# A change to a kernel

A Trainium2 kernel in raw Bass for eight cores. Each change is traced through the code before it is run; then its result is given, and at the end why.

## The inputs

From the reference program:

~~~python
kernel_name = 'mk_prb_d1_jaxref_2048_d7b596'
def setup_inputs(seed: int = 0):
    np.random.seed(seed)
    _w = jnp.asarray
    def _L0_attn_setup():
        import jax, jax.numpy as jnp
        import numpy as np
        B, S, D = (2, 2048, 2048)
        N_HEADS, N_KV_HEADS = (16, 4)
        HEAD_DIM = D // N_HEADS
        def _apply_rope(xh, positions):
            Dh = xh.shape[-1]
            half = Dh // 2
            freqs = 1.0 / 10000.0 ** (jnp.arange(half, dtype=jnp.float32) / half)
            angles = positions[:, None].astype(jnp.float32) * freqs[None, :]
            cos, sin = (jnp.cos(angles), jnp.sin(angles))
            xp = xh.reshape(*xh.shape[:-1], half, 2)
            x0, x1 = (xp[..., 0], xp[..., 1])
            r0 = x0 * cos - x1 * sin
            r1 = x0 * sin + x1 * cos
            return jnp.stack([r0, r1], axis=-1).reshape(xh.shape)
        key = jax.random.key(seed)
        ks = jax.random.split(key, 5)
        x = jax.random.normal(ks[0], (B, S, D), dtype=jnp.float32)
        W_q = jax.random.normal(ks[1], (D, D), dtype=jnp.float32) * 0.02
        W_k = jax.random.normal(ks[2], (D, N_KV_HEADS * HEAD_DIM), dtype=jnp.float32) * 0.02
        W_v = jax.random.normal(ks[3], (D, N_KV_HEADS * HEAD_DIM), dtype=jnp.float32) * 0.02
        W_o = jax.random.normal(ks[4], (D, D), dtype=jnp.float32) * 0.02
        return {'x': x, 'W_q': W_q, 'W_k': W_k, 'W_v': W_v, 'W_o': W_o}
    _L0_attn_in = _L0_attn_setup()
    def _L0_ffn_setup():
        import jax, jax.numpy as jnp
        import numpy as np
        HIDDEN = 2048
        INTER = 8192
        B, S = (4, 1024)
        def _qmatmul(x, w_int8, scale):
            y = jnp.einsum('bsh,ho->bso', x, w_int8.astype(x.dtype))
            return y * scale
        key = jax.random.key(seed)
        ks = jax.random.split(key, 7)
        x = jax.random.normal(ks[0], (B, S, HIDDEN), dtype=jnp.float32)
        w_gate = jax.random.randint(ks[1], (HIDDEN, INTER), -128, 128, dtype=jnp.int32).astype(jnp.int8)
        w_up = jax.random.randint(ks[2], (HIDDEN, INTER), -128, 128, dtype=jnp.int32).astype(jnp.int8)
        w_down = jax.random.randint(ks[3], (INTER, HIDDEN), -128, 128, dtype=jnp.int32).astype(jnp.int8)
        s_gate = jax.random.uniform(ks[4], (INTER,), dtype=jnp.float32) * 0.02 + 0.001
        s_up = jax.random.uniform(ks[5], (INTER,), dtype=jnp.float32) * 0.02 + 0.001
        s_down = jax.random.uniform(ks[6], (HIDDEN,), dtype=jnp.float32) * 0.02 + 0.001
        return {'x': x, 'w_gate': w_gate, 'w_up': w_up, 'w_down': w_down, 's_gate': s_gate, 's_up': s_up, 's_down': s_down}
    _L0_ffn_in = _L0_ffn_setup()
    _d = {
        "L0_attn_x": _L0_attn_in["x"],
        "L0_attn_W_q": _L0_attn_in["W_q"],
        "L0_attn_W_k": _L0_attn_in["W_k"],
        "L0_attn_W_v": _L0_attn_in["W_v"],
        "L0_attn_W_o": _L0_attn_in["W_o"],
        "L0_ffn_w_gate": _L0_ffn_in["w_gate"],
        "L0_ffn_w_up": _L0_ffn_in["w_up"],
        "L0_ffn_w_down": _L0_ffn_in["w_down"],
        "L0_ffn_s_gate": _L0_ffn_in["s_gate"],
        "L0_ffn_s_up": _L0_ffn_in["s_up"],
        "L0_ffn_s_down": _L0_ffn_in["s_down"],
    }
    _x0 = _d["L0_attn_x"]
    _d["L0_attn_x"] = jax.random.normal(jax.random.fold_in(jax.random.key(seed), 1), (8, 2048, 2048), dtype=_x0.dtype)
    del _x0
    return _d
~~~

## The kernel

This version passes the check below. Parts that the changes do not touch are left out, as marked.

~~~python
import contextlib
import math
import numpy as np
import concourse.bass as bass
import concourse.mybir as mybir
from concourse.bass_utils import run_bass_kernel_spmd
F32 = mybir.dt.float32
BF16 = mybir.dt.bfloat16
I8 = mybir.dt.int8
AF = mybir.ActivationFunctionType
ALU = mybir.AluOpType
AX = mybir.AxisListType
S = 2048
D = 2048
H = 16
G = 4
DC = 16
HB = 8
NT = 4
TS = 512
# ... lines 21 to 31 stand in the diff
        self.h = h
        self.n = 0
def build_program():
    nc = bass.Bass("TRN2", target_bir_lowering=False)
    dt = nc.dram_tensor
    x_nat = dt("x_nat", [S, D], F32, kind="ExternalInput").ap()
    xTd = dt("xT", [D, S], F32, kind="ExternalInput").ap()
    wqd = dt("wq", [H, 128, DC, 128], F32, kind="ExternalInput").ap()
# ... lines 40 to 48 stand in the diff
    cosd = dt("cosT", [128, S], F32, kind="ExternalInput").ap()
    sind = dt("sinT", [128, S], F32, kind="ExternalInput").ap()
    idd = dt("ident", [128, 128], F32, kind="ExternalInput").ap()
    outd = dt("outT", [D, S], F32, kind="ExternalOutput").ap()
    xscr = dt("xn_scr", [2, 128, DC, TS], BF16).ap()
    qscr = dt("q_scr", [H, NT, 128, TS], BF16).ap()
# ... lines 55 to 61 stand in the diff
        for tok in tokens:
            if tok is None:
                continue
            sem, val = tok
            if val > 0 and waited[eng].get(id(sem), 0) < val:
                waited[eng][id(sem)] = val
                streams[eng].append(lambda e, h=sem.h, v=val: e.wait_ge(h, v))
    stack = contextlib.ExitStack()
    with stack:
        mksem = lambda name: Sem(stack.enter_context(nc.semaphore(name)))
        done_by = {"t": mksem("s_t"), "v": mksem("s_v"), "s": mksem("s_s"), "g": mksem("s_g")}
        def op(eng, build):
            sem = done_by[eng]
            sem.n += 1
            streams[eng].append(lambda e, b=build, h=sem.h: b(e).then_inc(h, 1))
            return (sem, sem.n)
        def dma(eng, lane, build):
            lane.n += 16
            streams[eng].append(lambda e, b=build, h=lane.h: b(e).then_inc(h, 16))
            return (lane, lane.n)
        def mm(out, lhsT, rhs, start, stop):
            streams["t"].append(lambda t, o=out, l=lhsT, r=rhs, a=start, z=stop: t.matmul(
                o, l, r, start=a, stop=z, skip_group_check=True))
        def mm_last(out, lhsT, rhs, start, stop):
            return op("t", lambda t, o=out, l=lhsT, r=rhs, a=start, z=stop: t.matmul(
                o, l, r, start=a, stop=z, skip_group_check=True))
        top = [nc.sbuf_base + 31 & ~31]
        def place(name, shape, dtype, offset=None):
            size = 4 if dtype == F32 else 2
            for n in shape[1:]:
                size *= n
            if offset is None:
                offset = top[0]
                top[0] += size + 31 & ~31
            return nc.alloc_sbuf_tensor_at(name, shape, dtype, offset=offset)
# ... lines 97 to 100 left out
        KB = 1024
        ones = place("ones", [128, 128], BF16)
        sgh = place("sgh", [128, IC], F32)
        sgu = place("sgu", [128, IC], F32)
        sd_sb = place("sd_sb", [128, DC], F32)
        isq_sb = place("isq_sb", [128, 1], F32)
# ... lines 107 to 114 stand in the diff
        a_sm = region(14 * KB)
        a_ring = region(28 * KB)
        assert top[0] <= nc.sbuf_usable_end, (top[0], nc.sbuf_usable_end)
        ring = [place("ring%d" % i, [128, DC, 128], BF16, a_ring + 4 * KB * i) for i in range(RING)]
        wab = [place("wab%d" % i, [128, 7, HB, 128], BF16, a_ring + 14 * KB * i) for i in range(2)]
# ... lines 120 to 143 left out
        qmaxs = small("qmaxs", [128, G, H // G, NT])
        st6 = [small("st6_%d" % i, [128, 4, 6]) for i in range(2)]
        mv = [small("mv%d" % i, [128, 2, 2]) for i in range(2)]
# ... lines 147 to 176 stand in the diff
        l_wv = mksem("l_wv")
        l_cs = lanes("cs", NT)
        l_kst = lanes("kst", 2)
        l_vst = lanes("vst", 2)
        l_spill = lanes("spill", 2)
        l_xop = mksem("l_xop")
# ... lines 183 to 193 stand in the diff
                self.loaded, self.used = [], []
            def request(self, n):
                while len(self.loaded) <= min(n, len(self.sources) - 1):
                    k = len(self.loaded)
                    i = (self.first + k) % RING
                    wait("g", *([self.used[k - RING]] if k >= RING else self.gates[i]))
                    self.loaded.append(dma("g", l_ring[i], lambda g, d=ring[i], s=self.sources[k]: g.dma_start(
                        d[:], s)))
            def take(self, n):
                wait("t", self.loaded[n])
                return ring[(self.first + n) % RING]
            def release(self, n, done):
# ... lines 206 to 242 stand in the diff
        id_loaded = dma("g", l_id, lambda g: g.dma_start(ident[:], idd))
        wait("s", consts)
# ... lines 245 to 258 left out
        proj = Blocks([wkd[g] for g in range(G)] + [wqd[h] for h in range(H)], 1, [[]] * RING)
# ... lines 260 to 299 left out
        def ln_transpose(i, halves):
            t, sub = i // 4, i % 4
            wait("t", rows_ready[i])
            for half in range(2):
# ... lines 304 to 311 left out
                dst = xn[t][:, half * 8:half * 8 + 8, sub * 128:sub * 128 + 128]
# ... lines 313 to 322 left out
        spilled = [None, None]
        m_free = [None]
        av_free = [None]
        s_free = [None, None]
        with contextlib.ExitStack() as pro:
# ... lines 328 to 337 left out
            def norms(left):
                while len(behind) > left:
                    squared, k, dst = behind.pop(0)
                    wait("t", squared, m_free[0])
                    summed = mm_last(ps_m[:], ones[:], sqb[k][:], True, True)
                    sq_free[k] = summed
                    wait("v", summed)
                    m_free[0] = op("v", lambda v, d=dst: v.reduce_max(d, ps_m[:], axis=AX.X))
            def rotated(n, t, dst, biggest, between=()):
# ... lines 347 to 363 left out
                wait("s", freed, sq_free[r])
# ... lines 365 to 367 left out
                wait("g", freed, st_free[r])
# ... lines 369 to 372 left out
            def v_rows(t, sub, between=()):
                vb, tc = sub % 2, 4 * t + sub
                wait("t", wv_loaded, s_free[vb])
# ... lines 376 to 384 left out
                wait("y", s_free[vb])
# ... lines 386 to 413 left out
            stage = lambda t, j: (lambda: ln_stage(t, j))
# ... lines 415 to 433 left out
            for dst, src in ((sg_sb, sgd), (su_sb, sud), (sd_sb, sdd)):
                scales = dma("y", l_const, lambda y, d=dst, s=src: y.dma_start(d[:], s))
            groups = [(keys, 1, k) for k in range(4)] + [(v_rows, t, k) for t in (0, 1) for k in range(4)]
            groups += [(what, t, k) for t in (2, 3) for what in (keys, v_rows) for k in range(4)]
            for n, (what, t, k) in enumerate(groups):
# ... lines 439 to 442 left out
                if n == 11:
                    wait("g", x_loaded[15])
                    proj.request(RING - 1)
            wait("v", scales)
            op("v", lambda v: v.tensor_scalar_mul(sgh[:], sg_sb[:], 0.5))
# ... lines 448 to 457 stand in the diff
                    (XP7, xn[0], HB, xn[1], HB, ALU.add)]
            for h in range(H):
# ... lines 460 to 465 left out
                if h % 2 and sums:
                    slot, one, d1, two, d2, how = sums.pop(0)
                    xop_ready.append(op("v", lambda v, s=slot, a=one, i=d1, b=two, k=d2, f=how: v.tensor_tensor(
# ... lines 469 to 485 stand in the diff
                norms(0)
                wait("v", m_free[0])
                kmax_ready = op("v", lambda v: v.reduce_max(kmax[:], kmaxs[:], axis=AX.X))
                wait("v", kmax_ready)
                for g in range(G):
                    bias_ready = op("v", lambda v, g=g: v.tensor_scalar(
                        bias[:, g], qmaxs[:, g], kmax[:, g:g + 1], NEG_CBOUND, ALU.add, ALU.mult))
                wait("s", bias_ready)
# ... lines 494 to 513 stand in the diff
                done = mm_last(ps_f[bank][:], w[:, slot, HB - 1, :], X[:, x, HB - 1, :], False, stop)
                due, later[:] = later[:], []
                for f in due:
                    f()
                return done
            def on_u(build):
# ... lines 520 to 528 stand in the diff
                        th[k][:], src[:], AF.Tanh, scale=sgh[:, ic:ic + 1]))
                    def close():
                        wait("v", ready, tanh)
                        th_ready[k] = op("v", lambda v: v.scalar_tensor_tensor(
# ... lines 533 to 560 stand in the diff
                def freed(tok):
                    f_free[bank] = [tok]
# ... lines 563 to 629 stand in the diff
        ao_free = [None, None]
        hl_free = [None]
        acc_free = [None, None]
        exp_used = [[], [], [], []]
        def attention(p):
            kv_ready = [None] * G
            qr_ready = [None, None]
            def load_kv(g):
                b = g % 2
                wait("y", *kv_free[b])
# ... lines 640 to 650 left out
            def weigh():
# ... lines 652 to 655 left out
                if i == 0:
                    wait("t", av_free[0])
# ... lines 658 to 672 left out
            def total(c):
                wait("t", c["parts"], m_free[0])
# ... lines 675 to 677 left out
            def invert(c, half):
                wait("v", hl_free[0])
                cols = slice(half * 256, half * 256 + 256)
                c["inverse"] = op("v", lambda v: v.reciprocal(ps_m[:, cols], ps_m[:, cols]))
            def normalise(c):
# ... lines 683 to 687 left out
                ao_free[j % 2] = dma("y", l_ao[j % 2], lambda y: y.dma_start(ascr[t, :, h, :], ao[j % 2][:]))
            ending = {2: split, 4: total, 5: lambda c: invert(c, 1), 6: normalise}
# ... lines 690 to 696 stand in the diff
                    wait("t", qr_ready[j % 2], kv_ready[g])
                    mm(ps_s[:, 0, :], kr[b][:, 256 * i:256 * i + 128], q[:], True, True)
                    done = mm_last(ps_s[:, 1, :], kr[b][:, 256 * i + 128:256 * i + 256], q[:], True, True)
                    wait("s", done, *exp_used[k])
# ... lines 701 to 712 left out
                    else:
                        eng = "v" if i < 4 else "g"
                        wait(eng, e, *((first_e, acc_free[j % 2]) if i == 1 else (summed,)))
                        one = expT[:, (k + 3) % 4, :] if i == 1 else acc[:]
                        summed = op(eng, lambda x, d=acc, o=one, kk=k: x.tensor_add(d[:], o, expT[:, kk, :]))
# ... lines 718 to 720 left out
                    if i == 7:
                        wait("g", summed)
                        summed = op("g", lambda x, d=acc: x.tensor_add(d[:, 0:TS], d[:, 0:TS], d[:, TS:]))
# ... lines 724 to 732 left out
                    yield
            closing = dict(pending, av=evacuate(weigh()))
            yield
# ... lines 736 to 889 stand in the diff
            @block_.tensor
            def _(t):
# ... lines 892 to 894 left out
            def _(v):
# ... lines 896 to 898 left out
            def _(s):
# ... lines 900 to 902 left out
            def _(g):
# ... lines 904 to 906 left out
            def _(y):
# ... lines 908 to 910 left out
def _host_layouts(W_q, W_k, W_v, W_o, wg, wu, wd, s_gate, s_up, s_down):
# ... lines 912 to 915 left out
    m["wq"] = np.ascontiguousarray(
        W_q[:, perm_q].reshape(DC, 128, H, 128).transpose(2, 1, 0, 3))
    m["wk"] = np.ascontiguousarray(
        W_k[:, perm_k].reshape(DC, 128, G, 128).transpose(2, 1, 0, 3))
# ... lines 920 to 932 stand in the diff
    idx = np.arange(64, dtype=np.float64)
    freqs = 1.0 / 10000.0 ** (idx / 64.0)
    ang = freqs[:, None] * np.arange(S, dtype=np.float64)[None, :]
# ... lines 936 to 961 left out
~~~

## The check

Each version is built for the chip and then run in the instruction-level simulator with its race detector on. The run must end, and the outputs must be finite and agree with the reference within bounds. A version can fail by a data race, a semaphore race, a deadlock, NaN or inf, wrong values, a read of memory that it has not written, or a refusal by the build. The simulator fills memory that was never written with NaN and refuses most reads of bytes that still belong to an earlier tile.

## Change 1, to the kernel above

~~~diff
--- before.py
+++ after.py
@@ -21,11 +21,14 @@
 IC = 64
 NP = 2
 RING = 7
+CH = 4
+UNITS = 96
 LEAD = 56
+TAIL = 112
 STEPS = 261
 NEG_CBOUND = -1.02 / (2.0 * math.sqrt(128.0))
 INV_SQRT_HD = 1.0 / math.sqrt(128.0)
-W11, W22, WS5, WS2, WS6, WS7, WS1 = range(7)
+W11, W22, WS2, WS5, WS6, WS7, WS1 = range(7)
 X11, X22, XP1, XM3, XM4, XP6, XP7 = range(7)
 class Sem:
     def __init__(self, h):
@@ -40,9 +43,9 @@
     wkd = dt("wk", [G, 128, DC, 128], F32, kind="ExternalInput").ap()
     wvd = dt("wv", [128, DC, 512], F32, kind="ExternalInput").ap()
     wod = dt("wo", [DC, 128, DC, 128], F32, kind="ExternalInput").ap()
-    wgd = dt("wg8", [IC // 2, 128, 4, HB, 128], I8, kind="ExternalInput").ap()
-    wud = dt("wu8", [IC // 2, 128, 4, HB, 128], I8, kind="ExternalInput").ap()
-    wdd = dt("wd8", [DC, 4, 128, DC, 128], I8, kind="ExternalInput").ap()
+    wgd = dt("wg8", [IC // 2, 128, 6, HB, 128], I8, kind="ExternalInput").ap()
+    wud = dt("wu8", [IC // 2, 128, 6, HB, 128], I8, kind="ExternalInput").ap()
+    wdd = dt("wd8", [CH * HB, 128, 6, HB, 128], I8, kind="ExternalInput").ap()
     sgd = dt("sg", [128, IC], F32, kind="ExternalInput").ap()
     sud = dt("su", [128, IC], F32, kind="ExternalInput").ap()
     sdd = dt("sd", [128, DC], F32, kind="ExternalInput").ap()
@@ -55,7 +58,6 @@
     kscr = dt("k_scr", [G, 128, S], BF16).ap()
     vscr = dt("v_scr", [128, G, DC, 128], BF16).ap()
     ascr = dt("a_scr", [NT, 128, H, TS], BF16).ap()
-    fscr = dt("f_scr", [NP, 128, IC, TS], BF16).ap()
     streams = {"t": [], "v": [], "s": [], "g": [], "y": []}
     waited = {k: {} for k in streams}
     def wait(eng, *tokens):
@@ -107,8 +109,7 @@
         kmaxs = place("kmaxs", [128, G, NT], F32)
         kmax = place("kmax", [128, G], F32)
         bias = place("bias", [128, G, H // G, NT], F32)
-        qr = [place("qr%d" % i, [128, TS], BF16) for i in range(2)]
-        fst = [place("fst%d" % i, [128, TS], BF16) for i in range(2)]
+        ost_2 = place("ost2", [128, 2, TS], F32)
         a_r = [region(64 * KB), region(64 * KB)]
         a_kv = region(16 * KB)
         a_et = region(16 * KB)
@@ -147,30 +148,29 @@
         std = [small("std%d" % i, [128, 2]) for i in range(2)]
         rstd = [small("rstd%d" % i, [128, 2]) for i in range(2)]
         nmr = [small("nmr%d" % i, [128, 2]) for i in range(2)]
-        xop = [place("xop%d" % p, [128, 7, HB, TS], BF16, a_r[p]) for p in range(NP)]
-        m2c = [place("m2c%d" % p, [128, TS], F32, a_r[p] + 56 * KB) for p in range(NP)]
-        usum = [place("usum%d" % p, [128, TS], F32, a_r[p] + 58 * KB) for p in range(NP)]
-        fuse_a = [place("fuse_a%d" % p, [128, IC, TS], BF16, a_r[1 - p]) for p in range(NP)]
+        xop = place("xop", [128, 7, HB, TS], BF16, a_r[0])
+        m2c = place("m2c", [128, TS], F32, a_r[0] + 56 * KB)
+        usum = place("usum", [128, TS], F32, a_r[0] + 58 * KB)
+        qr = [place("qr%d" % i, [128, TS], BF16, a_r[0] + 60 * KB + KB * i) for i in range(2)]
+        fop = place("fop", [128, 7, HB, TS], BF16, a_r[1])
+        ost = [place("ost%d" % i, [128, 2, TS], F32, a_r[1] + 56 * KB + 4 * KB * i) for i in range(2)] + [ost_2]
         kr = [place("kr%d" % i, [128, S], BF16, a_kv + 4 * KB * i) for i in range(2)]
         vt = [place("vt%d" % i, [128, DC, 128], BF16, a_kv + 8 * KB + 4 * KB * i) for i in range(2)]
         expT = place("expT", [128, 4, 2 * TS], BF16, a_et)
         th = [place("th%d" % i, [128, TS], F32, a_et + 8 * KB + 2 * KB * i) for i in range(4)]
         acc_0 = place("acc_0", [128, 2 * TS], F32, a_sm)
-        acc_1 = [place("acc_1%d" % p, [128, 2 * TS], F32, a_r[p] + 60 * KB) for p in range(NP)]
+        acc_1 = place("acc_1", [128, 2 * TS], F32, a_sm + 4 * KB)
         hi = place("hi", [128, TS], BF16, a_sm + 8 * KB)
         lo = place("lo", [128, TS], BF16, a_sm + 9 * KB)
         av_sb = place("av_sb", [128, TS], F32, a_sm + 10 * KB)
         ao = [place("ao%d" % i, [128, TS], BF16, a_sm + 12 * KB + KB * i) for i in range(2)]
-        fuse_b = [place("fuse_b%d" % p, [128, IC, TS], BF16, a_r[p]) for p in range(NP)]
         att = [place("att0", [128, H, TS], BF16, a_kv), place("att1", [128, H, TS], BF16, a_et)]
-        xT_sb = [place("xT_sb%d" % i, [128, TS], F32, a_sm + 2 * KB * i) for i in range(2)]
-        out_sb = [place("out_sb%d" % i, [128, TS], F32, a_sm + 4 * KB + 2 * KB * i) for i in range(2)]
         ps_s = stack.enter_context(nc.psum_tensor("ps_s", [128, 2, 512], F32))
         ps_av = stack.enter_context(nc.psum_tensor("ps_av", [128, 512], F32))
         ps_m = stack.enter_context(nc.psum_tensor("ps_m", [128, 512], F32))
         lanes = lambda name, n: [mksem("l_%s%d" % (name, i)) for i in range(n)]
         l_ring = lanes("ring", RING)
-        l_w = [lanes("wa", 3), lanes("wb", 3)]
+        l_w = [lanes("wa", 2), lanes("wb", 2)]
         l_x = lanes("x", 4)
         l_const = mksem("l_const")
         l_id = mksem("l_id")
@@ -183,11 +183,9 @@
         l_kv = lanes("kv", 2)
         l_qr = lanes("qr", 2)
         l_ao = lanes("ao", 2)
-        l_fst = lanes("fst", 2)
-        l_fb = lanes("fb", 4)
         l_att = lanes("att", 2)
-        l_xT = lanes("xT", 2)
-        l_out = lanes("out", 2)
+        l_init = mksem("l_init")
+        l_out = lanes("out", 3)
         class Blocks:
             def __init__(self, sources, first, gates):
                 self.sources, self.first, self.gates = sources, first, gates
@@ -206,37 +204,36 @@
                 assert n == len(self.used)
                 self.used.append(done)
                 self.request(n + RING)
+        units = []
+        for c in range(CH):
+            for i in range(c * HB, c * HB + HB):
+                units += [("gate", i)] * (i == 0 or i % HB > 0) + [("up", i)]
+            units += [("gate", c * HB + HB)] * (c + 1 < CH) + [("down", c * HB + j) for j in range(HB)]
+        assert len(units) == UNITS
+        quarters = {"gate": wgd, "up": wud, "down": wdd}
         w_free = [[None] * 4, [None] * 4]
         w_ready = [[None] * 4, [None] * 4]
-        PLAIN, SUM52, SUM67, DIFF = range(4)
+        PLAIN, CROSS, SUM67, DIFF = range(4)
+        first_set = [0]
+        def set_of(u):
+            return (u + first_set[0]) % 2
         def load_operands(u, k):
-            s, src = u % 2, (wud if u % 2 else wgd)[u // 2]
-            slot, first = {PLAIN: (W11, src[:, 0:4:3]), SUM52: (WS5, src[:, 0:4:2]), SUM67: (WS6, src[:, 0:2])}[k]
-            wait("g", w_free[s][k])
-            w_ready[s][k] = dma("g", l_w[s][k], lambda g: g.dma_start(wab[s][:, slot:slot + 2], first))
-        def add_operands(u, k):
-            s, src = u % 2, (wud if u % 2 else wgd)[u // 2]
-            slot, second = {SUM52: (WS5, src[:, 1:4:2]), SUM67: (WS6, src[:, 2:4])}[k]
-            wait("g", w_ready[s][k])
-            w_ready[s][k] = dma("g", l_w[s][k], lambda g: g.dma_start(
-                wab[s][:, slot:slot + 2], second, accum_op=ALU.add))
-        def subtract_operands(u):
-            s = u % 2
-            wait("v", w_ready[s][PLAIN], w_free[s][DIFF])
-            w_ready[s][DIFF] = op("v", lambda v: v.tensor_sub(wab[s][:, WS1], wab[s][:, W11], wab[s][:, W22]))
-        def free_after(used):
-            w_free[0][:] = used[-7:-3]
-            w_free[1][:] = used[-3:] + used[-1:]
-        def first_operands(stage):
-            if stage == 0:
-                for k in (PLAIN, SUM52, SUM67):
-                    load_operands(0, k)
-            elif stage == 1:
-                for k in (SUM52, SUM67):
-                    add_operands(0, k)
-            else:
-                for k in (PLAIN, SUM52, SUM67):
-                    load_operands(1, k)
+            s, (kind, i) = set_of(u), units[u]
+            src = quarters[kind][i][:, 2 * k:2 * k + 2]
+            wait("g", w_free[s][k], w_ready[s][SUM67])
+            w_ready[s][k] = dma("g", l_w[s][k], lambda g: g.dma_start(wab[s][:, 2 * k:2 * k + 2], src))
+        def sum_operands(u):
+            s = set_of(u)
+            w = wab[s]
+            wait("v", w_ready[s][PLAIN], w_ready[s][CROSS], w_free[s][SUM67])
+            w_ready[s][SUM67] = op("v", lambda v: v.tensor_add(w[:, WS6:WS7 + 1], w[:, W11:W22 + 1], w[:, WS2:WS5 + 1]))
+            wait("v", w_free[s][DIFF])
+            w_ready[s][DIFF] = op("v", lambda v: v.tensor_sub(w[:, WS1], w[:, W11], w[:, W22]))
+        def add_operands(u):
+            s, (kind, i) = set_of(u), units[u]
+            wait("g", w_ready[s][SUM67])
+            w_ready[s][CROSS] = dma("g", l_w[s][CROSS], lambda g: g.dma_start(
+                wab[s][:, WS2:WS5 + 1], quarters[kind][i][:, 4:6], accum_op=ALU.add))
         op("g", lambda g: g.memset(ones[:], 1.0))
         op("g", lambda g: g.memset(eps_sb[:], 1e-5))
         consts = op("g", lambda g: g.memset(isq_sb[:], INV_SQRT_HD))
@@ -448,10 +445,11 @@
             wait("v", (done_by["v"], done_by["v"].n))
             scale_tables = op("v", lambda v: v.tensor_mul(sgu[:], sgh[:], su_sb[:]))
             wait("v", scale_tables)
+            wait("s", scales)
             pair_rows = (rows_ready[15], rows_free[3], v_last)
             wait("s", *pair_rows)
             wait("v", *pair_rows)
-            X = xop[0]
+            X = xop
             xop_ready = []
             sums = [(XP1, xn[0], 0, xn[1], HB, ALU.add), (XM3, xn[1], 0, xn[1], HB, ALU.subtract),
                     (XM4, xn[0], HB, xn[0], 0, ALU.subtract), (XP6, xn[0], 0, xn[1], 0, ALU.add),
@@ -469,17 +467,18 @@
                         X[:, s], a[:, i:i + HB, :], b[:, k:k + HB, :], f)))
                 if h == 10:
                     op("s", lambda s: s.activation(spare[:, 1:2], isq_sb[:], AF.Exp))
+                if h == 10:
+                    w_free[0][:2] = proj.used[13:15]
+                    load_operands(0, PLAIN)
+                    load_operands(0, CROSS)
                 if h == 12:
-                    w_free[0][:] = proj.used[13:16] + [None]
-                    load_operands(0, PLAIN)
-                if h == 13:
-                    load_operands(0, SUM52)
-                    load_operands(0, SUM67)
-                if h == 14:
-                    first_operands(1)
-            free_after(proj.used)
-            subtract_operands(0)
-            first_operands(2)
+                    w_free[0][2:] = proj.used[15:17]
+                    sum_operands(0)
+                    add_operands(0)
+                init = dma("y", l_init, lambda y, d=h * 128: y.dma_start(outd[d:d + 128, :], xTd[d:d + 128, :]))
+            w_free[1][:] = proj.used[17:20] + proj.used[19:20]
+            load_operands(1, PLAIN)
+            load_operands(1, CROSS)
             pro_free = [[t_free[0]], [t_free[1]], list(bank_free[0]), list(bank_free[1])]
             av_free[0] = bank_free[2][0]
             def finish_norms():
@@ -494,20 +493,37 @@
                 wait("g", bias_ready)
         ps_f = [stack.enter_context(nc.psum_tensor("ps_f%d" % i, [128, 512], F32)) for i in range(4)]
         f_free = pro_free
+        ost_free = [None] * 3
+        ost_turn = [0]
+        out_last = {}
+        def take_ost():
+            b = ost_turn[0] % 3
+            ost_turn[0] += 1
+            return b
+        def add_to_output(p, dc, b, cols, written):
+            wait("g", written, out_last.get((p, dc), init))
+            t0 = 2 * p * TS
+            out_last[p, dc] = ost_free[b] = dma("g", l_out[b], lambda g: g.dma_start(
+                outd[dc * 128:dc * 128 + 128, t0 + cols.start * TS:t0 + cols.stop * TS].rearrange(
+                    "q (t s) -> q t s", s=TS), ost[b][:, cols], accum_op=ALU.add))
         th_free = [None] * 4
-        fst_free = [None, None]
-        fst_turn = [0]
         roles = [0, 1, 2, 3]
-        stored = [None, None]
-        def gate_up(p, pair_ready, blocks):
+        fop_ready = [None] * 7
+        fop_read = [None]
+        x_read = [None]
+        def ffn(p, pair_ready, blocks, hooks):
             wait("t", *pair_ready)
-            X, U, m2 = xop[p], usum[p], m2c[p]
+            U, m3 = usum, m2c
             th_ready = [None] * 4
-            m2_free, u_last = [None], [None]
+            m3_free, u_last = [None], [None]
             later = []
+            staged = {}
             def product(u, slot, piece, x, bank, start, stop, needs):
-                w = wab[u % 2]
-                wait("t", w_ready[u % 2][piece], *needs)
+                w = wab[set_of(u)]
+                X = fop if units[u][0] == "down" else xop
+                wait("t", w_ready[set_of(u)][piece], *needs)
+                if units[u][0] == "down":
+                    wait("t", fop_ready[x])
                 for d in range(HB - 1):
                     mm(ps_f[bank][:], w[:, slot, d, :], X[:, x, d, :], start and d == 0, False)
                     yield
@@ -520,9 +536,7 @@
                 wait("v", u_last[0])
                 u_last[0] = op("v", build)
                 return u_last[0]
-            def result(u, k, bank, ready, freed):
-                ic, up = 2 * (u // 2) + k // 2, u % 2
-                src = ps_f[bank]
+            def gate_result(ic, k, src, ready, freed):
                 def squash():
                     wait("s", ready, th_free[k])
                     tanh = op("s", lambda s: s.activation(
@@ -533,28 +547,51 @@
                             th[k][:], th[k][:], 1.0, src[:], ALU.add, ALU.mult))
                         freed(th_ready[k])
                     later.append(close)
-                if not up:
-                    if k in (0, 3):
-                        later.append(squash)
-                    else:
-                        squash()
-                    return
-                wait("v", ready, th_ready[k])
-                if k % 2 == 0:
-                    dst = fuse_a[p][:, ic, :]
+                if k in (0, 3):
+                    later.append(squash)
                 else:
-                    b = fst_turn[0] % 2
-                    fst_turn[0] += 1
-                    wait("v", fst_free[b])
-                    dst = fst[b][:]
+                    squash()
+            def up_result(ic, k, src, ready, freed):
+                i = ic // 2 % HB
+                wait("v", ready, th_ready[k], fop_read[0])
+                slot = {0: X11, 1: XP6, 2: XM4, 3: X22}[k]
                 th_free[k] = op("v", lambda v: v.scalar_tensor_tensor(
-                    dst, src[:], sgu[:, ic:ic + 1], th[k][:], ALU.mult, ALU.mult))
-                if k % 2 == 0:
-                    fuse_ready[ic] = th_free[k]
+                    fop[:, slot, i, :], src[:], sgu[:, ic:ic + 1], th[k][:], ALU.mult, ALU.mult))
+                fop_ready[slot] = th_free[k]
+                freed(th_free[k])
+                def combine(dst, one, two, how):
+                    wait("v", fop_ready[one], fop_ready[two])
+                    fop_ready[dst] = op("v", lambda v: v.tensor_tensor(
+                        fop[:, dst, i, :], fop[:, one, i, :], fop[:, two, i, :], how))
+                if k == 1:
+                    combine(XM3, XP6, X22, ALU.subtract)
+                if k == 2:
+                    combine(XP7, XM4, X22, ALU.add)
+                if k == 0:
+                    combine(XP1, X11, X22, ALU.add)
+                    combine(XP6, XP6, X11, ALU.add)
+                    combine(XM4, XM4, X11, ALU.subtract)
+            def down_result(j, k, src, ready, freed):
+                dc, tile = 2 * (j % HB) + k // 2, k % 2
+                def scale():
+                    b = staged[dc] = staged[dc] if dc in staged else take_ost()
+                    wait("s", ready, ost_free[b])
+                    written = op("s", lambda s: s.activation(
+                        ost[b][:, tile, :], src[:], AF.Identity, scale=sd_sb[:, dc:dc + 1]))
+                    freed(written)
+                    if tile == 0:
+                        add_to_output(p, dc, b, slice(0, 2), written)
+                        del staged[dc]
+                if k in (0, 3):
+                    later.append(scale)
                 else:
-                    wait("y", th_free[k])
-                    stored[b] = fst_free[b] = dma("y", l_fst[b], lambda y: y.dma_start(fscr[p, :, ic, :], fst[b][:]))
-                freed(th_free[k])
+                    scale()
+            def result(u, k, bank, ready, freed):
+                kind, i = units[u]
+                if kind == "down":
+                    down_result(i, k, ps_f[bank], ready, freed)
+                else:
+                    (gate_result if kind == "gate" else up_result)(2 * i + k // 2, k, ps_f[bank], ready, freed)
             def from_u(u, k, bank, sign, done):
                 wait("v", done, u_last[0])
                 c = op("v", lambda v: v.tensor_tensor(ps_f[bank][:], ps_f[bank][:], U[:], sign))
@@ -563,67 +600,76 @@
                 result(u, k, bank, c, freed)
             def to_u(u, k, bank, done):
                 def freed(tok):
-                    f_free[bank] = [on_u(lambda v: v.tensor_sub(U[:], U[:], ps_f[bank][:]))]
+                    f_free[bank] = [tok, on_u(lambda v: v.tensor_sub(U[:], U[:], ps_f[bank][:]))]
+                wait("v", done)
                 result(u, k, bank, done, freed)
-            for u in range(IC):
-                B, A, C, Dk = roles
-                free = w_free[u % 2]
-                more = u + 1 < IC
-                done = yield from product(u, WS2, 1, X11, B, True, False, f_free[B])
-                wait("s", done, m2_free[0])
-                copied = op("s", lambda s, b=B: s.activation(m2[:], ps_f[b][:], AF.Copy))
+            for u in range(UNITS):
+                A, B, C, Dk = roles
+                free = w_free[set_of(u)]
+                more = u + 1 < UNITS
+                done = yield from product(u, W11, PLAIN, XM3, A, True, False, f_free[A])
+                wait("s", done, m3_free[0])
+                copied = op("s", lambda s, b=A: s.activation(m3[:], ps_f[b][:], AF.Copy))
+                if not more:
+                    blocks.gates[3] = [done, w_ready[set_of(u)][DIFF]]
+                    blocks.request(2 + (set_of(u) == 1))
                 yield
-                done = yield from product(u, W11, 0, XM3, A, True, False, f_free[A])
+                done = yield from product(u, WS2, CROSS, X11, B, True, False, f_free[B])
+                wait("v", done, copied)
+                m2_read = m3_free[0] = on_u(lambda v, a=B: v.tensor_add(U[:], m3[:], ps_f[a][:]))
+                yield
+                done = yield from product(u, WS1, DIFF, XP1, C, True, True, f_free[C])
+                free[DIFF] = done
                 if not more:
-                    blocks.gates[3] = [done, w_ready[1][3]]
-                    blocks.request(2)
-                wait("v", done, copied)
-                m3_read = m2_free[0] = on_u(lambda v, a=A: v.tensor_add(U[:], m2[:], ps_f[a][:]))
+                    blocks.gates[3] = blocks.gates[3] + [done]
+                wait("v", done)
+                m1_read = on_u(lambda v, c=C: v.tensor_add(U[:], U[:], ps_f[c][:]))
                 if more:
-                    add_operands(u + 1, SUM52)
+                    sum_operands(u + 1)
+                    add_operands(u + 1)
                 yield
-                done = yield from product(u, WS1, 3, XP1, C, True, True, f_free[C])
-                free[3] = done
-                wait("v", done)
-                if more:
-                    subtract_operands(u + 1)
-                m1_read = on_u(lambda v, c=C: v.tensor_add(U[:], U[:], ps_f[c][:]))
+                done = yield from product(u, WS6, SUM67, XP6, Dk, True, True, f_free[Dk])
+                from_u(u, 3, Dk, ALU.subtract, done)
                 yield
-                done = yield from product(u, WS6, 2, XP6, Dk, True, True, f_free[Dk])
-                from_u(u, 3, Dk, ALU.subtract, done)
-                if more:
-                    add_operands(u + 1, SUM67)
+                done = yield from product(u, WS5, CROSS, X22, A, False, True, [copied])
+                free[CROSS] = m5_done = done
+                if u + 2 < UNITS:
+                    load_operands(u + 2, CROSS)
+                to_u(u, 1, A, done)
                 yield
-                done = yield from product(u, W22, 0, XM4, B, False, True, [copied])
-                free[0] = done
-                if u + 2 < IC:
+                done = yield from product(u, W22, PLAIN, XM4, B, False, True, [m2_read])
+                free[PLAIN] = done
+                if u + 2 < UNITS:
                     load_operands(u + 2, PLAIN)
+                if not more:
+                    if set_of(u):
+                        blocks.gates[4] = blocks.gates[5] = [done]
+                        blocks.request(5)
+                    else:
+                        blocks.gates[0] = blocks.gates[1] = [done]
+                        blocks.request(4)
                 to_u(u, 2, B, done)
                 yield
-                done = yield from product(u, WS5, 1, X22, A, False, True, [m3_read])
-                free[1] = done
-                if u + 2 < IC:
-                    load_operands(u + 2, SUM52)
+                done = yield from product(u, WS7, SUM67, XP7, C, True, True, [m1_read])
+                free[SUM67] = done
+                if u == UNITS - 2:
+                    for i in ((4, 5, 6), (0, 1, 2))[set_of(u + 1)]:
+                        blocks.gates[i] = [done]
                 if not more:
-                    blocks.gates[4] = blocks.gates[5] = [done]
-                    blocks.request(4)
-                to_u(u, 1, A, done)
-                yield
-                done = yield from product(u, WS7, 2, XP7, C, True, True, [m1_read])
-                free[2] = done
-                if u + 2 < IC:
-                    load_operands(u + 2, SUM67)
-                if u == IC - 2:
-                    blocks.gates[0] = blocks.gates[1] = blocks.gates[2] = [done]
-                if not more:
-                    blocks.gates[6] = [done]
+                    blocks.gates[6 if set_of(u) else 2] = [done]
                     blocks.request(RING - 1)
+                kind, i = units[u]
+                if kind == "down" and i % HB == HB - 1:
+                    fop_read[0] = done
+                if (kind, i) == ("up", IC // 2 - 1):
+                    x_read[0] = done
                 from_u(u, 0, C, ALU.add, done)
-                roles[:] = [Dk, B, A, C]
+                roles[:] = [Dk, A, B, C]
+                if u in hooks:
+                    hooks[u]()
                 yield
             while later:
                 later.pop(0)()
-            gate_up_done[0] = done
         kv_free = [[], []]
         qr_free = [None, None]
         avs_free = [None]
@@ -690,7 +736,7 @@
             for j in range(32):
                 g, r, t = j // 8, j % 8 // 2, 2 * p + j % 2
                 q, b = qr[j % 2], g % 2
-                acc, summed = (acc_0, acc_1[p])[j % 2], None
+                acc, summed = (acc_0, acc_1)[j % 2], None
                 for i in range(8):
                     k = (8 * j + i) % 4
                     wait("t", *s_free)
@@ -736,154 +782,95 @@
             for i in sorted(ending):
                 ending[i](closing)
                 yield
-        out_free = [None, None]
-        xT_free = [None, None]
-        gate_up_done = [None]
-        def project(p, tile, blocks, fuse, fuse_tokens, att_ready, hooks):
-            t0 = (2 * p + tile) * TS
-            xT_ready = [None, None]
-            n0 = 80 * tile
-            turn = [n0]
-            def load_xT(dc):
-                wait("y", xT_free[dc % 2])
-                xT_ready[dc % 2] = dma("y", l_xT[dc % 2], lambda y: y.dma_start(
-                    xT_sb[dc % 2][:], xTd[dc * 128:dc * 128 + 128, t0:t0 + TS]))
-            def down(dc):
-                bank = ps_f[dc % 4]
-                for part in range(4):
-                    n = turn[0]
-                    turn[0] += 1
-                    w = blocks.take(n)
-                    if part == 0:
-                        wait("t", *f_free[dc % 4])
-                    wait("t", *fuse_tokens(part))
+        def project(p, blocks, att_ready, hooks):
+            turn = 0
+            for dc in range(DC):
+                w = blocks.take(dc)
+                b = take_ost()
+                for tile in range(2):
+                    bank = turn % 4
+                    turn += 1
+                    wait("t", *f_free[bank], att_ready[tile])
                     for j in range(DC - 1):
-                        mm(bank[:], w[:, j, :], fuse[:, 16 * part + j, :], part == 0 and j == 0, False)
-                    done = mm_last(bank[:], w[:, DC - 1, :], fuse[:, 16 * part + 15, :], False, part == 3)
-                    blocks.release(n, done)
-                    if (dc, part) in hooks:
-                        hooks[dc, part]()
-                return done
-            def out(dc, down_done):
-                bank = (ps_s[:, 0, :], ps_s[:, 1, :], ps_av[:], ps_m[:])[dc % 4]
-                n = turn[0]
-                turn[0] += 1
-                w = blocks.take(n)
-                wait("t", *wo_free[dc % 4])
-                wait("t", *att_ready())
-                for j in range(DC - 1):
-                    mm(bank, w[:, j, :], att[tile][:, j, :], j == 0, False)
-                done = mm_last(bank, w[:, DC - 1, :], att[tile][:, DC - 1, :], False, True)
-                blocks.release(n, done)
-                b = dc % 2
-                wait("v", down_done, xT_ready[b], out_free[b])
-                f = op("v", lambda v: v.scalar_tensor_tensor(
-                    out_sb[b][:], ps_f[dc % 4][:], sd_sb[:, dc:dc + 1], xT_sb[b][:], ALU.mult, ALU.add))
-                f_free[dc % 4] = [f]
-                xT_free[b] = f
-                wait("v", f, done)
-                f = op("v", lambda v: v.tensor_add(out_sb[b][:], out_sb[b][:], bank))
-                wo_free[dc % 4] = [f]
-                wait("y", f)
-                out_free[b] = dma("y", l_out[b], lambda y: y.dma_start(
-                    outd[dc * 128:dc * 128 + 128, t0:t0 + TS], out_sb[b][:]))
-                return done
-            before = down(0)
-            load_xT(0)
-            for dc in range(1, DC):
-                now = down(dc)
-                load_xT(dc)
-                done = out(dc - 1, before)
-                before = now
-            return out(DC - 1, before)
+                        mm(ps_f[bank][:], w[:, j, :], att[tile][:, j, :], j == 0, False)
+                    done = mm_last(ps_f[bank][:], w[:, DC - 1, :], att[tile][:, DC - 1, :], False, True)
+                    wait("s", done, ost_free[b])
+                    written = op("s", lambda s, b=b, t=tile, k=bank: s.activation(ost[b][:, t, :], ps_f[k][:], AF.Copy))
+                    f_free[bank] = [written]
+                    if dc == DC - 1:
+                        add_to_output(p, dc, b, slice(tile, tile + 1), written)
+                        b = take_ost()
+                blocks.release(dc, done)
+                if dc < DC - 1:
+                    add_to_output(p, dc, b, slice(0, 2), written)
+                if dc in hooks:
+                    hooks[dc]()
+            return done
         last_pool = (done_by["g"], done_by["g"].n)
         stores = [(l, l.n) for l in (*l_kst, *l_vst, *l_spill)]
         wait("s", last_pool, *stores)
         wait("v", last_pool, (done_by["t"], done_by["t"].n), *stores, *xop_ready)
         wait("y", (done_by["v"], done_by["v"].n), *stores)
         pair_ready = xop_ready
-        s_free[:] = [tok for tok in s_free]
         for p in range(NP):
-            fuse_ready = [None] * IC
-            srcs = []
-            for tile in range(2):
-                for dc in range(DC + 1):
-                    srcs += [wdd[dc, part] for part in range(4)] if dc < DC else []
-                    srcs += [wod[dc - 1]] if dc else []
-            blocks = Blocks(srcs, 1, [None] * RING)
+            blocks = Blocks([wod[dc] for dc in range(DC)], 4 * p, [None] * RING)
             att_steps = attention(p)
             next(att_steps)
             n_mm = n_step = 0
-            for _ in gate_up(p, pair_ready, blocks):
+            att_ready = []
+            hooks = {}
+            if p + 1 < NP:
+                xop_ready = []
+                def load_raw():
+                    wait("y", x_read[0], *spilled)
+                    for slot, src in ((X11, xscr[0, :, 0:HB]), (XM4, xscr[0, :, HB:DC]),
+                                      (XM3, xscr[1, :, 0:HB]), (X22, xscr[1, :, HB:DC])):
+                        raw = dma("y", l_xop, lambda y, s=slot, f=src: y.dma_start(xop[:, s], f))
+                    xop_ready.append(raw)
+                def combine(dst, one, two, how):
+                    wait("v", *xop_ready)
+                    xop_ready.append(op("v", lambda v: v.tensor_tensor(xop[:, dst], xop[:, one], xop[:, two], how)))
+                def combined(*what):
+                    return lambda: combine(*what)
+                hooks = {UNITS - 7: load_raw}
+            for _ in ffn(p, pair_ready, blocks, hooks):
                 n_mm += 1
                 if p == 0 and n_mm == HB:
                     finish_norms()
-                while n_step < STEPS * (n_mm - LEAD) // (7 * HB * IC - LEAD):
+                while n_step < min(STEPS, STEPS * (n_mm - LEAD) // (7 * HB * UNITS - LEAD - TAIL)):
                     next(att_steps)
                     n_step += 1
-            assert n_step == STEPS
-            wo_free = [s_free, s_free, [av_free[0]], [m_free[0]]]
-            ends = {}
-            done_v = (done_by["v"], done_by["v"].n)
-            xT_free[:] = [done_v, done_v]
-            out_free[:] = [done_v, done_v]
-            att_stored = [(l, l.n) for l in l_ao]
-            last_t = (done_by["t"], done_by["t"].n)
-            def fetch_att(i, src):
-                def fetch():
-                    wait("y", done_v, last_t, *att_stored)
-                    ends[i] = dma("y", l_att[i], lambda y: y.dma_start(att[i][:], src))
-                return fetch
-            def fetch_fuse(a, dst, src):
-                def fetch():
-                    wait("y", done_v, last_t, *stored)
-                    ends["f", a // 16] = dma("y", l_fb[a // 16], lambda y: y.dma_start(dst, src))
-                return fetch
-            fetch_att(0, ascr[2 * p])()
-            hooks = {(2, 1): fetch_att(1, ascr[2 * p + 1])}
-            for k in range(8):
-                hooks[3 + k, 1] = fetch_fuse(8 * k, fuse_b[p][:, 8 * k:8 * k + 8, :], fscr[p, :, 8 * k:8 * k + 8, :])
-            done = project(p, 0, blocks, fuse_a[p], lambda part: fuse_ready[16 * part:16 * part + 16],
-                           lambda: [ends[0]], hooks)
-            kv_free[:] = [[done], [done]]
+                if n_step == STEPS and not att_ready:
+                    wait("y", *[(done_by[e], done_by[e].n) for e in "tvsg"], *[(l, l.n) for l in l_ao])
+                    for tile in range(2):
+                        att_ready.append(dma("y", l_att[tile], lambda y, t=tile, f=ascr[2 * p + tile]: y.dma_start(
+                            att[t][:], f)))
             hooks = {}
             if p + 1 < NP:
-                X2 = xop[p + 1]
-                xop_ready = []
-                def load_raw():
-                    wait("y", done, *spilled)
-                    for slot, src in ((X11, xscr[0, :, 0:HB]), (XM4, xscr[0, :, HB:DC]),
-                                      (XM3, xscr[1, :, 0:HB]), (X22, xscr[1, :, HB:DC])):
-                        raw = dma("y", l_xop, lambda y, s=slot, f=src: y.dma_start(X2[:, s], f))
-                    xop_ready.append(raw)
-                def combine(dst, one, two, how):
-                    wait("v", *xop_ready)
-                    xop_ready.append(op("v", lambda v: v.tensor_tensor(X2[:, dst], X2[:, one], X2[:, two], how)))
-                def combined(*what):
-                    return lambda: combine(*what)
-                hooks = {(0, 1): load_raw,
-                         (3, 3): combined(XP1, X11, X22, ALU.add),
-                         (4, 3): combined(XP6, X11, XM3, ALU.add),
-                         (5, 3): combined(XP7, XM4, X22, ALU.add),
-                         (6, 3): combined(XM3, XM3, X22, ALU.subtract),
-                         (7, 3): combined(XM4, XM4, X11, ALU.subtract)}
-            out_done = project(p, 1, blocks, fuse_b[p], lambda part: [ends["f", part]],
-                               lambda: [ends[1]], hooks)
+                def first_operands(u):
+                    load_operands(u, PLAIN)
+                    load_operands(u, CROSS)
+                def unit_0():
+                    first_set[0] = 1
+                    w_free[1][:2] = blocks.used[11:13]
+                    first_operands(0)
+                def sums_0():
+                    w_free[1][2:] = [blocks.used[13]] * 2
+                    sum_operands(0)
+                    add_operands(0)
+                def unit_1():
+                    w_free[0][:] = blocks.used[14:16] + blocks.used[9:11]
+                    first_operands(1)
+                hooks = {1: combined(XP1, X11, X22, ALU.add), 2: combined(XP6, X11, XM3, ALU.add),
+                         3: combined(XP7, XM4, X22, ALU.add), 4: combined(XM3, XM3, X22, ALU.subtract),
+                         5: combined(XM4, XM4, X11, ALU.subtract), 12: unit_0, 13: sums_0, 15: unit_1}
+            done = project(p, blocks, att_ready, hooks)
             if p + 1 < NP:
                 pair_ready = xop_ready
-                free_after(blocks.used)
-                for stage in range(3):
-                    first_operands(stage)
-                subtract_operands(0)
-                stores = [(l, l.n) for l in l_out]
-                last_v = (done_by["v"], done_by["v"].n)
-                wait("s", out_done, last_v)
-                wait("v", out_done, *stores)
-                wait("g", last_v, *stores)
-                f_free = [list(f) for f in f_free]
-                s_free[:] = [last_v]
-                av_free[0] = m_free[0] = last_v
-                exp_used = [[], [], [], []]
+                kv_free[:] = [[done], [done]]
+                wait("s", done)
+                wait("v", done)
+                wait("g", (done_by["v"], done_by["v"].n))
         for lane in l_out:
             wait("y", (lane, lane.n))
         with nc.Block() as block_:
@@ -920,13 +907,15 @@
     m["wv"] = np.ascontiguousarray(W_v.reshape(DC, 128, 512).transpose(1, 0, 2))
     m["wo"] = np.ascontiguousarray(
         W_o.reshape(DC, 128, DC, 128).transpose(2, 1, 0, 3))
-    quarters = lambda w: np.ascontiguousarray(
-        w.reshape(2, DC // 2, 128, IC // 2, 2, 128).transpose(3, 2, 4, 0, 1, 5)
-    ).reshape(IC // 2, 128, 4, DC // 2, 128)
-    m["wg8"] = quarters(wg)
-    m["wu8"] = quarters(wu)
-    m["wd8"] = np.ascontiguousarray(
-        wd.reshape(4, DC, 128, DC, 128).transpose(3, 0, 2, 1, 4))
+    def quarters(w):
+        w = w.transpose(0, 4, 1, 2, 3, 5)
+        return np.ascontiguousarray(np.stack(
+            [w[:, :, a, b] for a, b in ((0, 0), (1, 1), (1, 0), (0, 1), (1, 1), (0, 0))], axis=2))
+    inner = lambda w: quarters(w.reshape(2, HB, 128, IC // 2, 2, 128).transpose(3, 4, 0, 1, 2, 5))
+    m["wg8"] = inner(wg)
+    m["wu8"] = inner(wu)
+    m["wd8"] = quarters(wd.reshape(CH, HB, 2, 128, HB, 2, 128).transpose(0, 4, 5, 2, 1, 3, 6).reshape(
+        CH * HB, 2, 2, HB, 128, 128))
     m["sg"] = np.ascontiguousarray(s_gate.reshape(IC, 128).T)
     m["su"] = np.ascontiguousarray(s_up.reshape(IC, 128).T)
     m["sd"] = np.ascontiguousarray(s_down.reshape(DC, 128).T)
~~~

### Trace

1. Hunks in order.
 - Constants: CH=4, UNITS=96, TAIL=112, slots WS2=2 and WS5=3.
 - DRAM: wg8/wu8/wd8 carry six quarters; fscr is gone.
 - SBUF: qr and fst leave the fixed area and ost2 enters; xop, fop, ost, qr and acc_1 are re-placed; xT_sb, out_sb and the fuse buffers go.
 - Semaphores: l_w has 2+2 lanes, l_init is new, l_out has 3.
 - Operand loading: `set_of`, `sum_operands`, `add_operands`.
 - Prologue: early loads at h=10 and 12, and the init DMA of outT.
 - `ffn` replaces `gate_up` and includes the down projection. `add_to_output` accumulates to DRAM.
 - Product order and bank roles change. `project` now covers only W_o.
 - The main loop gets hooks and an earlier att load. The host layouts change.

2. Unit count. Chunk 0 gives 16 gate/up + 1 gate + 8 down = 25. Chunks 1 and 2 give 15+1+8 = 24 each, and chunk 3 gives 15+8 = 23. The sum is 96, as asserted. Yields are 7·8·96 = 5376. STEPS is reached at n_mm = 5376-112 = 5264 = 94·56, when two down units remain.

3. Weight layout. `inner` yields [unit, out, K, d, p, col], and `quarters` makes [unit, p, six, d, col]. Slots 0,1 are W11,W22. Slots 2,3 are first W21,W12. `w[:, WS6:WS7+1]` becomes W11+W21, W22+W12, and WS1 = W11-W22. The accumulate then makes WS2 = W21+W22 and WS5 = W12+W11. Down: rows split as (c,i,half,p), matching ic = 2(8c+i)+half. Integer sums within ±256 are exact in bf16.

4. Algebra. U = M3+M2, then +M1. k=3 is M6-M1-M2-M3 = W21X12+W22X22. A = M3+M5 leaves U = M1+M2-M5. B = M2+M4 leaves U = M1-M4-M5. k=0 is M7+U = W11X11+W12X21. All four outputs are right. The deferred gate closes run at the ends of products 6 and 7, so both U subtractions precede `from_u(u, 0, ...)`.

5. fop. Results arrive as k=3,1,2,0. XP6 first holds X12 and XM4 holds X21. XM3 = X12-X22, XP7 = X21+X22, then XP1 = X11+X22, XP6 += X11, XM4 -= X11. Could XP6 be rewritten while the XM3 operation reads it? The XP6 combine waits for fop_ready[X11], a later count on s_v than XM3's, so that is closed. The next chunk's write waits for fop_read[0], the final product of the eighth down unit.

6. Weight hazards. CROSS for u+2 loads after product 5, PLAIN after product 6. Sums for u+1 wait for both loads and for the previous SUM67/DIFF readers. The accumulate waits for `w_ready[s][SUM67]`, so the raw W21/W12 have been read first. DIFF's read of W11/W22 is covered because product 3 waited for it before product 6 freed PLAIN. The load and the accumulate share a lane but never overlap in flight.

7. PSUM. Product 5 into A waits for `copied`, product 6 into B for m2_read, product 7 into C for m1_read. The next roles are Dk,A,B,C. Deferred k=0 frees C by the end of the next unit's product 2 at the latest, before its use as Dk at product 4. m3 is overwritten only after m3_free = m2_read.

8. Question: in a down unit, do ScalarE and VectorE touch one bank together? `down_result` for k=1,2 issues the activation reading src, and `freed` then issues `tensor_sub(U, U, ps_f[bank])` on Vector, waiting only for done and u_last. Both are reads, so no value is unordered, and f_free keeps both tokens for the next matmul. The Trainium skill's page on PSUM says that even reads by two engines on one bank and quadrant collide on silicon. On the chip this is a real hazard. It fails here only if the simulator counts read-read as a conflict, and the printed lines do not settle that. It stays open as the main risk.

9. Output staging. k=3 stages odd dc at the end of product 5, and k=2 completes it. k=1 stages even dc, and k=0 completes it in the next unit's product 1 or in the final flush. `written` for tile 0 is the later count on s_s, so both halves are present. Each accumulate waits for out_last or init. The Trainium skill's DMA page says accumulates on the same bytes need the earlier semaphore, and that chain supplies it. Init's last token is the full 16·16 = 256 total, so a partial count cannot pass. Each l_out lane is reused only after ost_free has been waited for on Scalar and `written` on Pool.

10. Ring against wab. Rings 0..2 are wab0 slots 0..5; ring 3 is wab0 slot 6 plus wab1 slot 0; rings 4..6 are wab1 slots 1..6. At p=0 the last unit is set 1. request(3) uses gates 0..2 from unit 94, and gate 3 = product 1 plus DIFF. Gates 4,5 follow product 6, and gate 6 product 7. At p=1, first=4 and the last set is 0. request(2) takes rings 4,5,6, then 0 and 1 after product 6, then 2 and 3 with product 3's token added. No gate stays None when unpacked.

11. Handover. Prologue block k sits in ring (1+k)%7, so 13..16 are rings 0..3 and 17..19 are rings 4..6, matching w_free. The slices need block 14 released by h=10 and block 16 by h=12; the release lies in left-out lines that precede the code. For p=1, blocks 11,12,13 free wab1 and 14,15,9,10 free wab0; hooks run after `blocks.release`.

12. Att loads. att1 covers expT and th, but the last up unit is 87 and loading starts at 94 after waits on all four engines and l_ao. Before p=1, kv_free, Scalar and Vector wait for `done`. load_raw at unit 89 waits for x_read, set at unit 87. Its combines carry the right signs and each waits for all of xop_ready.

13. Space. qr and fst took 4·1024 = 4096 bytes, and ost2 takes 4096, so the fixed sum is unchanged. qr ends at a_r[0]+62 KB, both ost at a_r[1]+64 KB, and acc_1 fits between acc_0 and hi. Could qr meet prologue data? The queue y waits for the latest Vector count and all stores. The placement of sqb, which finish_norms still reads later, is not shown.

14. Operands. Vector operations read at most one PSUM tensor. Pool issues the cast and accumulate DMAs, which SWDGE requires. Scalar waits for `scales` before reading sd_sb. The bf16 sums in fop add some rounding, though the same scheme already serves gate/up.

15. No certain fault was found. The riskiest new access is the pair of reads in step 8; `f_free[bank] = [tok, on_u(...)]` closes it against the next write, though not against a read-read bank conflict. The unseen qr neighbourhood comes next. The forecast is a pass with moderate confidence.

Verdict before the run: it passes the check (chance of passing: 66 in 100).

### Result

The version failed with a data race.

~~~text
PsumBankConflict: PSUM bank conflict (core 0): DVE READ(ps_f3) and the earlier Activation READ(ps_f3) both use PSUM bank 7, partitions 0-31, and nothing orders them: the earlier instruction is Activation instruction #262 and engine DVE is only synchronized with Activation instructions through #259.
Prior Instruction I-26750 : ACT Activation out=[dt.float32@ost1_115_set+512:[[1024, 128], [1, 512]]] in=[dt.float32@ps_f3_set:[[512, 128], [1, 512]], 0, dt.float32@sd_sb_46_set:[[16, 128], [1, 1]], 0] func=ActivationFunctionType.Identity  update:S[s_s]++1
Current Instruction I-20286 : DVE TensorTensor out=[dt.float32@usum_110_set:[[512, 128], [1, 512]]] in=[dt.float32@usum_110_set:[[512, 128], [1, 512]], dt.float32@ps_f3_set:[[512, 128], [1, 512]]] op=AluOpType.subtract  update:S[s_v]++1
~~~

## Trying a fix

Step 8 found it: Activation #262 is `down_result`'s `ost1` write at tile 1, reading `ps_f3`. DVE, synchronized only through #259, reads `ps_f3` in `to_u`'s subtract from `usum`. The subtract must wait for `tok`; mending `freed` covers k=1 and k=2.

~~~diff
--- before.py
+++ after.py
@@ -601,4 +601,5 @@
             def to_u(u, k, bank, done):
                 def freed(tok):
+                    wait("v", tok)
                     f_free[bank] = [tok, on_u(lambda v: v.tensor_sub(U[:], U[:], ps_f[bank][:]))]
                 wait("v", done)
~~~

Vector now starts each subtraction only after Scalar has read the same bank; for gate and up units the token is Vector's own. The token is always recorded before the wait, so no cycle arises, even through `ost_free` and Pool. No space or lane count moves. The other printed bank readers are already chained. What remains is a second fault hidden behind the first, in the placements, the ring handover or values of the new down projection. Chance of passing: 80 in 100.

The patched version passed the check.

The run confirms that making Vector wait for `tok` orders the two reads, and that no second fault stood behind them in this check; the patched version was not run on a chip. The patch cures the fault for `k == 1` and `k == 2`. What it gives up is Vector running ahead: in a down unit its queue now also waits out Scalar's wait for `ost_free[b]`. Gate and up units gain no new cross-engine order.

## Why change 1 failed

The deciding rule is in the message: a ScalarE read and a VectorE read on one PSUM bank and quadrant conflict when nothing orders them; by the Trainium skill's PSUM page, two such reads that overlap in time raise `PSUM_COLLISION` and mostly return wrong data. A chip can be harmed too, since nothing keeps the two reads apart. In the passing kernel a gate result reached the subtraction through `close`, after `wait("v", ready, tanh)`, and an up result read on Vector only.

The trace in hindsight. Step 8 found the exact pair and quoted the rule, then left it open: "It fails here only if the simulator counts read-read as a conflict". The check runs with a race detector, and the page's "reads against reads included" called for counting the pair as a conflict.

Step 15 was wrong in its conclusion. "No certain fault was found" is false, since no wait orders the two reads, and the forecast of a pass rested on it. Its remark on `f_free[bank] = [tok, on_u(...)]` is true: the line protects only the next matmul's write and not one read against the other, which already named the gap.

Comparing `down_result` with `gate_result` would have shown the missing wait: `close` has `wait("v", ready, tanh)`, while the down path had no Vector wait on `written` until the patched version. The other risk of step 15, the unseen neighbourhood of `qr`, brought no failure in that version's run.

To carry over. When a PSUM result gains a reader on a second engine, look for waits that order the two readers themselves, directly or through another engine. Ordering each against the matmuls before and after does not prevent a read-read collision on one bank and quadrant.
